# A change to a kernel

A Trainium2 kernel in Tile for eight cores. Each change is traced through the code before it is run; then its result is given, and at the end why.

## The inputs

From the reference program:

~~~python
kernel_name = 'mk_recurrent_d1_jaxref_r4_177763'
_drawn_inputs = setup_float32
def setup_float32(seed: int=0):
    np.random.seed(seed)
    _w = jnp.asarray
    def _L0_attn_setup():
        import jax, jax.numpy as jnp
        import numpy as np
        D_INNER = 512
        D_STATE = 16
        DT_RANK = 128
        BATCH = 2
        SEQLEN = 512
        key = jax.random.key(0)
        ks = jax.random.split(key, 5)
        x = jax.random.normal(ks[0], (BATCH, SEQLEN, D_INNER), dtype=jnp.float32)
        x_proj_w = jax.random.normal(ks[1], (DT_RANK + 2 * D_STATE, D_INNER), dtype=jnp.float32) * (1.0 / np.sqrt(D_INNER))
        dt_proj_w = jax.random.normal(ks[2], (D_INNER, DT_RANK), dtype=jnp.float32) * (1.0 / np.sqrt(DT_RANK))
        dt_proj_b = jax.random.normal(ks[3], (D_INNER,), dtype=jnp.float32) * 0.1
        a_init = jnp.broadcast_to(jnp.arange(1, D_STATE + 1, dtype=jnp.float32)[None, :], (D_INNER, D_STATE))
        A_log = jnp.log(a_init)
        D_param = jnp.ones((D_INNER,), dtype=jnp.float32)
        return {'x': x, 'x_proj_w': x_proj_w, 'dt_proj_w': dt_proj_w, 'dt_proj_b': dt_proj_b, 'A_log': A_log, 'D_param': D_param}
    _L0_attn_in = _L0_attn_setup()
    def _L0_ffn_setup():
        import jax, jax.numpy as jnp
        import numpy as np
        N, S, D = (8, 512, 512)
        O = 512
        E = 8
        K = 2
        key = jax.random.key(0)
        ks = jax.random.split(key, 5)
        scale_in = 1.0 / np.sqrt(D)
        x = jax.random.normal(ks[0], (N, S, D), dtype=jnp.float32)
        gate_w = jax.random.uniform(ks[1], (D, E), dtype=jnp.float32, minval=-scale_in, maxval=scale_in)
        gate_b = jax.random.uniform(ks[2], (E,), dtype=jnp.float32, minval=-scale_in, maxval=scale_in)
        expert_w = jax.random.uniform(ks[3], (E, D, O), dtype=jnp.float32, minval=-scale_in, maxval=scale_in)
        expert_b = jax.random.uniform(ks[4], (E, O), dtype=jnp.float32, minval=-scale_in, maxval=scale_in)
        return {'x': x, 'gate_w': gate_w, 'gate_b': gate_b, 'expert_w': expert_w, 'expert_b': expert_b}
    _L0_ffn_in = _L0_ffn_setup()
    _d = {'L0_attn_x': _L0_attn_in['x'], 'L0_attn_x_proj_w': _L0_attn_in['x_proj_w'], 'L0_attn_dt_proj_w': _L0_attn_in['dt_proj_w'], 'L0_attn_dt_proj_b': _L0_attn_in['dt_proj_b'], 'L0_attn_A_log': _L0_attn_in['A_log'], 'L0_attn_D_param': _L0_attn_in['D_param'], 'L0_ffn_gate_w': _L0_ffn_in['gate_w'], 'L0_ffn_gate_b': _L0_ffn_in['gate_b'], 'L0_ffn_expert_w': _L0_ffn_in['expert_w'], 'L0_ffn_expert_b': _L0_ffn_in['expert_b']}
    _x0 = _d['L0_attn_x']
    _d['L0_attn_x'] = jax.random.normal(jax.random.fold_in(jax.random.key(0), 1), (16, 512, 512), dtype=_x0.dtype)
    del _x0
    return _d
def setup_float32(seed=0):
    import zlib
    import numpy as np
    out = dict(_drawn_inputs(seed))
    spreads = {'L0_attn_D_param': (1.0, 0.2)}
    factors = {}
    for name, (base, spread) in spreads.items():
        noise = np.random.default_rng([zlib.crc32(name.encode()), seed]).standard_normal(out[name].shape)
        drawn = base * np.exp(spread * noise) if base else spread * noise
        out[name] = jnp.asarray(drawn.astype(out[name].dtype))
    for name, factor in factors.items():
        out[name] = (out[name] * factor).astype(out[name].dtype)
    return out
def setup_inputs():
    return {k: jnp.asarray(v).astype(jnp.bfloat16) for k, v in setup_float32(0).items()}
~~~

## The kernel

This version passes the check below.

~~~python
from concourse import mybir, bass
from concourse.masks import make_identity
dt = mybir.dt
ALU = mybir.AluOpType
AF = mybir.ActivationFunctionType
AX = mybir.AxisListType
BF = dt.bfloat16
F32 = dt.float32
EPS = 1e-5
NT = 23
def input_shard_spec():
    return {"L0_attn_x": (("core_a", "core_b", "hbm"), None, None)}
def kernel(tc, ins, outs):
    nc = tc.nc
    x = ins["L0_attn_x"]
    out = outs[0]
    groups = [list(range(8))]
    cm = tc.tile_pool(name="cst", bufs=1)
    cst = cm.__enter__()
    cw = tc.tile_pool(name="wrk", bufs=3)
    wrk = cw.__enter__()
    ce_ = tc.tile_pool(name="early", bufs=1)
    early = ce_.__enter__()
    cp = tc.tile_pool(name="ps", bufs=1, space=bass.MemoryType.PSUM)
    ps = cp.__enter__()
    cd = tc.tile_pool(name="dram", bufs=1, space=bass.MemoryType.DRAM)
    dram = cd.__enter__()
    UNITS = [(0, 1, 0, 2), (1, 1, 0, 2), (2, 2, 0, 1), (2, 2, 1, 1)]
    xs = early.tile([128, 8, 512], BF, name="xs")
    xv = x.rearrange("b (kt p par) d -> par b p kt d", par=2, p=128)
    wxp = early.tile([128, 512], BF, name="wxp")
    wxb = early.tile([32, 512], BF, name="wxb")
    wdt = early.tile([128, 4, 128], BF, name="wdt")
    alog = early.tile([128, 4, 16], BF, name="alog")
    bdt_row = early.tile([1, 512], BF, name="bdt_row")
    dpar_row = early.tile([1, 512], BF, name="dpar_row")
    gw = early.tile([128, 4, 8], BF, name="gw")
    gb_row = early.tile([1, 8], BF, name="gb_row")
    nc.sync.dma_start(out=xs[:, 0:2, :], in_=xv[0, 0])
    nc.scalar.dma_start(out=xs[:, 2:4, :], in_=xv[0, 1])
    nc.sync.dma_start(out=xs[:, 4:6, :], in_=xv[1, 0])
    nc.scalar.dma_start(out=xs[:, 6:8, :], in_=xv[1, 1])
    nc.sync.dma_start(out=gw[:], in_=ins["L0_ffn_gate_w"].rearrange("(c p) e -> p c e", p=128))
    nc.sync.dma_start(out=wxp[:], in_=ins["L0_attn_x_proj_w"][0:128, :])
    nc.sync.dma_start(out=wxb[:], in_=ins["L0_attn_x_proj_w"][128:160, :])
    nc.sync.dma_start(out=wdt[:], in_=ins["L0_attn_dt_proj_w"].rearrange("(c p) r -> p c r", p=128))
    nc.sync.dma_start(out=bdt_row[:], in_=ins["L0_attn_dt_proj_b"][:].unsqueeze(0))
    nc.sync.dma_start(out=gb_row[:], in_=ins["L0_ffn_gate_b"][:].unsqueeze(0))
    nc.sync.dma_start(out=dpar_row[:], in_=ins["L0_attn_D_param"][:].unsqueeze(0))
    nc.sync.dma_start(out=alog[:], in_=ins["L0_attn_A_log"].rearrange("(c p) n -> p c n", p=128))
    ident = cst.tile([128, 128], BF, name="ident")
    make_identity(nc, ident[:])
    ones = cst.tile([128, 128], BF, name="ones")
    nc.vector.memset(ones[:], 1.0)
    mhalf = cst.tile([128, 8], F32, name="mhalf")
    nc.vector.memset(mhalf[:], -0.5)
    zeros = early.tile([128, 512], BF, name="zeros")
    nc.vector.memset(zeros[:], 0.0)
    xsl = dram.tile([NT * 128, 512], BF, name="xsl")
    ysl = dram.tile([NT * 128, 512], BF, name="ysl")
    def zfill(i0, i1):
        nc.sync.dma_start(out=xsl[i0 * 128:i1 * 128, :].rearrange("(i p) d -> p i d", p=128),
                          in_=zeros[:].unsqueeze(1).broadcast_to([128, i1 - i0, 512]))
    zfill(0, NT)
    dcat = cst.tile([128, 4, 3, 512], BF, name="dcat")
    nc.vector.memset(dcat[:, :, 2, :].rearrange("p c (b k) -> p c b k", b=2)[:, :, :, 0:1], 1e30)
    duo = cst.tile([128, 4, 2, 258], BF, name="duo")
    nc.vector.memset(duo[:, :, :, 0:1], 0.0)
    tri = early.tile([128, 128], BF, name="tri")
    nc.gpsimd.affine_select(out=tri[:], in_=ones[:], compare_op=ALU.is_gt, fill=0.0, base=0, pattern=[[1, 128]], channel_multiplier=-1)
    iota8 = early.tile([128, 8], F32, name="iota8")
    nc.gpsimd.iota(iota8[:], pattern=[[1, 8]], base=0, channel_multiplier=0, allow_small_or_imprecise_dtypes=True)
    iotaT = early.tile([128, NT], F32, name="iotaT")
    nc.gpsimd.iota(iotaT[:], pattern=[[1, NT]], base=0, channel_multiplier=0, allow_small_or_imprecise_dtypes=True)
    iotaP = early.tile([128, 1], F32, name="iotaP")
    nc.gpsimd.iota(iotaP[:], pattern=[[0, 1]], base=0, channel_multiplier=1, allow_small_or_imprecise_dtypes=True)
    am = cst.tile([128, 4, 16], F32, name="am")
    pg = ps.tile([128, 8, 8], F32, name="pg", tag="y", bufs=1)
    xTs = {}
    wxpT = early.tile([128, 4, 160], BF, name="wxpT")
    wdtT = early.tile([128, 512], BF, name="wdtT")
    mv = early.tile([128, 8, 2], F32, name="mv")
    stt = early.tile([128, 8, 6], F32, name="stt")
    rstd = early.tile([128, 8], F32, name="rstd")
    nmr = early.tile([128, 8], F32, name="nmr")
    xn = cst.tile([128, 8, 512], BF, name="xn")
    xnT = cst.tile([128, 4, 1024], BF, name="xnT")
    dtT = early.tile([128, 1024], BF, name="dtT")
    bcT = early.tile([32, 1024], BF, name="bcT")
    scr = dram.tile([32, 1024], BF, name="scr")
    cols = cst.tile([128, 24], F32, name="cols")
    be = cst.tile([128, 16, 512], BF, name="be")
    ce = cst.tile([128, 16, 512], BF, name="ce")
    co = cst.tile([128, 16, 512], BF, name="co")
    bct = cst.tile([128, 8, 32], F32, name="bct")
    dut = cst.tile([128, 8, 512], BF, name="dut")
    diagB = cst.tile([128, 4, 16, 128], BF, name="diagB")
    diagD = cst.tile([128, 4, 128], BF, name="diagD")
    diagS = cst.tile([128, 4, 128], BF, name="diagS")
    k2 = lambda ap: ap.rearrange("p (b k) -> p b k", b=2)
    ACP = nc.scalar.copy
    VCP = nc.vector.tensor_copy
    def gate_tr(t, eng):
        pt = ps.tile([128, 4, 128], BF, name="ptx", tag="m", bufs=3)
        for c in range(4):
            nc.tensor.transpose(pt[:, c, :], xs[:, t, c * 128:(c + 1) * 128], ident[:])
        xT = early.tile([128, 4, 128], BF, name="xT", bufs=3)
        eng(xT[:], pt[:])
        xTs[t] = xT
    def gate_mm(t):
        for c in range(4):
            nc.tensor.matmul(pg[:, t, :], xTs[t][:, c, :], gw[:, c, :], start=(t == 0 and c == 0), stop=(t == 7 and c == 3))
    def keep_warm(n):
        pw = ps.tile([128, 512], F32, name="pw", tag="u", bufs=3)
        for i in range(n):
            nc.tensor.matmul(pw[:], ones[:], zeros[:], start=True, stop=True)
    def tr_wxp():
        pt = ps.tile([128, 4, 160], BF, name="ptw", tag="m", bufs=3)
        for c in range(4):
            nc.tensor.transpose(pt[:, c, 0:128], wxp[:, c * 128:(c + 1) * 128], ident[:])
            nc.tensor.transpose(pt[:, c, 128:160], wxb[:, c * 128:(c + 1) * 128], ident[0:32, 0:32])
        ACP(wxpT[:], pt[:])
    def tr_wdt():
        pt = ps.tile([128, 512], BF, name="ptd", tag="m", bufs=3)
        for c in range(4):
            nc.tensor.transpose(pt[:, c * 128:(c + 1) * 128], wdt[:, c, :], ident[:])
        ACP(wdtT[:], pt[:])
    def pcol():
        pc = ps.tile([128, 512], F32, name="pcol", tag="m", bufs=3)
        for c in range(4):
            nc.tensor.matmul(pc[:, c:c + 1], bdt_row[0:1, c * 128:(c + 1) * 128], ones[0:1, 0:1], start=(c == 0), stop=False)
        for c in range(4):
            nc.tensor.matmul(pc[:, 4 + c:5 + c], dpar_row[0:1, c * 128:(c + 1) * 128], ones[0:1, 0:1], start=False, stop=False)
        for c in range(4):
            nc.tensor.matmul(pc[:, 8:16], ones[:], gw[:, c, :], start=False, stop=False)
        nc.tensor.matmul(pc[:, 16:24], ones[0:1, :], gb_row[:], start=False, stop=True)
        ACP(cols[:], pc[:, 0:24])
    def stat_a(h0):
        sl = slice(h0, h0 + 4)
        nc.vector.tensor_scalar(rstd[:, sl], mv[:, sl, 1], EPS, None, ALU.add)
        nc.gpsimd.tensor_tensor(rstd[:, sl], rstd[:, sl], mhalf[:, sl], ALU.pow)
    def stat_b(h0):
        sl = slice(h0, h0 + 4)
        nc.vector.scalar_tensor_tensor(nmr[:, sl], mv[:, sl, 0], -1.0, rstd[:, sl], ALU.mult, ALU.mult)
    def norm(t):
        nc.vector.tensor_scalar(xn[:, t, :], xs[:, t, :], rstd[:, t:t + 1], nmr[:, t:t + 1], ALU.mult, ALU.add)
    def xn_tr(t, eng):
        pt = ps.tile([128, 4, 128], BF, name="ptx", tag="m", bufs=3)
        for c in range(4):
            nc.tensor.transpose(pt[:, c, :], xn[:, t, c * 128:(c + 1) * 128], ident[:])
        eng(xnT[:, :, t * 128:(t + 1) * 128], pt[:])
    def proj_dt(par, eng):
        sl = slice(par * 512, par * 512 + 512)
        pm = ps.tile([128, 512], F32, name="pdt", tag="u", bufs=3)
        for c in range(4):
            nc.tensor.matmul(pm[:], wxpT[:, c, 0:128], xnT[:, c, sl], start=(c == 0), stop=(c == 3))
        eng(dtT[:, sl], pm[:])
    def proj_bc(par, eng):
        sl = slice(par * 512, par * 512 + 512)
        pm = ps.tile([128, 512], F32, name="pbc", tag="u", bufs=3)
        for c in range(4):
            nc.tensor.matmul(pm[0:32, :], wxpT[:, c, 128:160], xnT[:, c, sl], start=(c == 0), stop=(c == 3))
        eng(bcT[:, sl], pm[0:32, :])
        nc.sync.dma_start(out=scr[:, sl], in_=bcT[:, sl])
    def bcast(n0, n1):
        nsl = slice(n0, n1)
        nc.sync.dma_start(out=be[:, nsl, :], in_=scr[n0:n1, 511:1023].partition_broadcast(128))
        nc.sync.dma_start(out=co[:, nsl, :], in_=scr[16 + n0:16 + n1, 512:1024].partition_broadcast(128))
        nc.sync.dma_start(out=ce[:, nsl, :], in_=scr[16 + n0:16 + n1, 0:512].partition_broadcast(128))
    def tr_bc():
        pb = ps.tile([128, 8, 32], BF, name="pbct", tag="m", bufs=3)
        for t in range(8):
            nc.tensor.transpose(pb[:, t, :], bcT[:, t * 128:(t + 1) * 128], ident[0:32, 0:32])
        VCP(bct[:], pb[:])
    def soft(c):
        for par in range(2):
            pm = ps.tile([128, 512], F32, name="pdl", tag="u", bufs=3)
            nc.tensor.matmul(pm[:], wdtT[:, c * 128:(c + 1) * 128], dtT[:, par * 512:par * 512 + 512], start=True, stop=True)
            nc.scalar.activation(dcat[:, c, par, :], pm[:], AF.Softplus, bias=cols[:, c:c + 1])
    dues = {}
    def prep_a(c):
        nc.vector.tensor_tensor(k2(dcat[:, c, 2, :])[:, :, 1:256], k2(dcat[:, c, 0, :])[:, :, 1:256],
                                k2(dcat[:, c, 1, :])[:, :, 0:255], ALU.add)
        due = wrk.tile([128, 512], BF, name="due", bufs=1)
        dues[c] = due
        nc.vector.tensor_tensor(due[:], dcat[:, c, 0, :], xnT[:, c, 0:512], ALU.mult)
        nc.vector.tensor_tensor(duo[:, c, :, 1:257], k2(dcat[:, c, 1, :]), k2(xnT[:, c, 512:1024]), ALU.mult)
    def prep_b(c, eng):
        pt = ps.tile([128, 4, 128], BF, name="ptu", tag="m", bufs=3)
        for k in range(4):
            nc.tensor.transpose(pt[:, k, :], dues[c][:, k * 128:(k + 1) * 128], ident[:])
        eng(dut[:, 0:4, c * 128:(c + 1) * 128], pt[:])
    def prep_odd(c, eng):
        pt = ps.tile([128, 4, 128], BF, name="ptu", tag="m", bufs=3)
        for k in range(4):
            nc.tensor.transpose(pt[:, k, :], duo[:, c, k // 2, 1 + (k % 2) * 128:129 + (k % 2) * 128], ident[:])
        eng(dut[:, 4:8, c * 128:(c + 1) * 128], pt[:])
    def mk_diag(q, nv):
        for i in range(8):
            n, k = q * 2 + i // 4, i % 4
            if i >= nv:
                nc.scalar.activation(diagB[:, k, n, :], ident[:], AF.Copy, scale=bct[:, k, n:n + 1])
            else:
                nc.vector.tensor_scalar(diagB[:, k, n, :], ident[:], bct[:, k, n:n + 1], None, ALU.mult)
    GRP = [(u, q) for u in range(4) for q in range(8)]
    NG = len(GRP)
    st8 = [dict() for _ in range(NG)]
    yt = {}
    def blk(u, i):
        c0, ncn, b0, nb = UNITS[u]
        if ncn == 1:
            return i, c0, i
        return b0 * 2 + i % 2, c0 + i // 2, (i % 2) * 2 + i // 2
    def bc4(u, a, nsl):
        c0, ncn, b0, nb = UNITS[u]
        v = a[:, nsl, :].rearrange("p n (b k) -> p n b k", b=2)
        if ncn == 2:
            v = v[:, :, b0:b0 + 1, :].broadcast_to([128, 2, 2, 256])
        return v
    f4 = lambda ap: ap.rearrange("p n (b k) -> p n b k", b=2)
    def exps(i, js=(0, 1)):
        u, q = GRP[i]
        c0, ncn, b0, nb = UNITS[u]
        if 0 in js:
            st8[i]["E"] = wrk.tile([128, 3, 2, 512], BF, name="E")
        E = st8[i]["E"]
        for j in js:
            n = q * 2 + j
            if ncn == 1:
                ii = [nc.scalar.activation(E[:, :, j, :], dcat[:, c0, :, :], AF.Exp, scale=am[:, c0, n:n + 1])]
            else:
                ii = [nc.scalar.activation(E[:, :, j, s * 256:(s + 1) * 256], dcat[:, c0 + s, :, b0 * 256:(b0 + 1) * 256],
                                           AF.Exp, scale=am[:, c0 + s, n:n + 1]) for s in range(2)]
    def mulG(i):
        u, q = GRP[i]
        G = wrk.tile([128, 2, 512], BF, name="G")
        st8[i]["G"] = G
        nc.gpsimd.tensor_tensor(f4(G[:]), bc4(u, co, slice(q * 2, q * 2 + 2)), f4(st8[i]["E"][:, 1]), ALU.mult)
    def mulTa(i):
        u, q = GRP[i]
        c0, ncn, b0, nb = UNITS[u]
        t1 = wrk.tile([128, 2, 512], BF, name="t1", bufs=2)
        st8[i]["t1"] = t1
        if ncn == 1:
            du = duo[:, c0, :, 0:256]
        else:
            du = duo[:, c0:c0 + 2, b0, 0:256]
        nc.vector.tensor_tensor(f4(t1[:]), bc4(u, be, slice(q * 2, q * 2 + 2)), du.unsqueeze(1).broadcast_to([128, 2, 2, 256]), ALU.mult)
    def mulTb(i):
        t1 = st8[i]["t1"]
        nc.vector.tensor_tensor(t1[:], t1[:], st8[i]["E"][:, 0], ALU.mult)
    def udiag(i, j):
        u, q = GRP[i]
        up = ps.tile([128, 512], F32, name="u", tag="u", bufs=3)
        st8[i]["u", j] = up
        for m in range(4):
            k, c, _ = blk(u, m)
            nc.tensor.matmul(up[:, m * 128:(m + 1) * 128], dut[:, k, c * 128:(c + 1) * 128], diagB[:, k, q * 2 + j, :],
                             start=(m == 0), stop=False)
    def uident(i, j):
        nc.tensor.matmul(st8[i]["u", j][:], ident[:], st8[i]["t1"][:, j, :], start=False, stop=True)
    def scan(i, j):
        if j == 0:
            st8[i]["h"] = wrk.tile([128, 2, 512], BF, name="h", bufs=2)
        nc.vector.tensor_tensor_scan(st8[i]["h"][:, j, :], st8[i]["E"][:, 2, j, :], st8[i]["u", j][:], 0.0, ALU.mult, ALU.add)
    def mulPe(i):
        nc.vector.tensor_tensor(st8[i]["G"][:], st8[i]["G"][:], st8[i]["h"][:], ALU.mult)
    def mulPo(i):
        u, q = GRP[i]
        po = wrk.tile([128, 2, 512], BF, name="po")
        st8[i]["po"] = po
        eng = nc.vector if i in DVE_PO else nc.gpsimd
        eng.tensor_tensor(f4(po[:]), bc4(u, ce, slice(q * 2, q * 2 + 2)), f4(st8[i]["h"][:]), ALU.mult)
    def start_y(u):
        y = ps.tile([128, 8, 128], F32, name="y", tag="y", bufs=1)
        yt[u] = y
        for par in range(2):
            for m in range(4):
                k, c, o = blk(u, m)
                t = par * 4 + k
                nc.tensor.matmul(y[:, par * 4 + o, :], xnT[:, c, t * 128:(t + 1) * 128], diagD[:, c, :], start=(m == 0), stop=False)
        for m in range(4):
            k, c, o = blk(u, m)
            nc.tensor.matmul(y[:, 4 + o, :], diagS[:, k, :], dut[:, 4 + k, c * 128:(c + 1) * 128], start=False, stop=False)
    def yacc(i):
        u, q = GRP[i]
        if q == 0:
            start_y(u)
        y = yt[u]
        for j in range(2):
            for par in range(2):
                src = st8[i]["G"] if par else st8[i]["po"]
                for m in range(4):
                    _, _, o = blk(u, m)
                    nc.tensor.matmul(y[:, par * 4 + o, :], src[:, j, m * 128:(m + 1) * 128], ident[:], start=False,
                                     stop=(q == 7 and j == 1 and m == 3))
    lg = early.tile([128, 8, 8], F32, name="lg")
    lt = early.tile([128, 8, 8], F32, name="lt")
    B88 = [128, 8, 8]
    bt = lambda ap: ap.unsqueeze(1).broadcast_to(B88)
    be_ = lambda ap: ap.unsqueeze(2).broadcast_to(B88)
    mx = early.tile([128, 8, 8], F32, name="mx")
    ix = early.tile([128, 8, 8], dt.uint32, name="ix")
    ixf = early.tile([128, 2, 8], F32, name="ixf")
    oh = early.tile([128, 2, 8, 8], F32, name="oh")
    sel = early.tile([128, 9, 8], BF, name="sel")
    nc.vector.memset(sel[:, 8, :], 0.0)
    o8 = early.tile([128, 8], F32, name="o8")
    nc.vector.memset(o8[:], 1.0)
    pr = ps.tile([128, 9, 8], F32, name="pr", tag="m", bufs=3)
    ci = early.tile([128, 2, 8], dt.int32, name="ci")
    ntl = early.tile([128, 8], F32, name="ntl")
    incl = early.tile([128, 8], F32, name="incl")
    sb8 = early.tile([128, 8], F32, name="sb8")
    S = early.tile([128, 8, 8], F32, name="S")
    slot = cst.tile([128, 2, 8], dt.int32, name="slot")
    sk = early.tile([128, 2, 8, 8], F32, name="sk")
    sf = early.tile([128, 2, 8], F32, name="sf")
    ge = early.tile([8, NT, 8], F32, name="ge")
    ef = early.tile([8, NT], F32, name="ef")
    eid = cst.tile([1, NT], dt.int32, name="eid")
    ohT = cst.tile([8, NT], BF, name="ohT")
    bcp = early.tile([128, 4, 16], F32, name="bcp")
    bcs = early.tile([128, 4], F32, name="bcs")
    def route_a():
        nc.vector.tensor_tensor(lg[:], pg[:], be_(rstd[:]), ALU.mult)
        nc.vector.tensor_tensor(lt[:], bt(cols[:, 8:16]), be_(nmr[:]), ALU.mult)
        nc.vector.tensor_tensor(lt[:], lt[:], bt(cols[:, 16:24]), ALU.add)
        nc.vector.tensor_tensor(lg[:], lg[:], lt[:], ALU.add)
        for t in range(8):
            nc.vector.max(mx[:, t, :], lg[:, t, :])
        for t in range(8):
            nc.vector.max_index(ix[:, t, :], mx[:, t, :], lg[:, t, :])
        nc.vector.tensor_copy(ixf[:], ix[:, :, 0:2].rearrange("p t k -> p k t"))
        for k in range(2):
            nc.vector.tensor_tensor(oh[:, k], bt(iota8[:]), be_(ixf[:, k, :]), ALU.is_equal)
        nc.vector.tensor_tensor(sel[:, 0:8], oh[:, 0], oh[:, 1], ALU.add)
    def route_pe():
        nc.tensor.matmul(pr[:], tri[:], sel[:], start=True, stop=False)
        for t in range(8):
            nc.tensor.matmul(pr[:, t + 1:9, :], ones[:], sel[:, t:t + 1, :].broadcast_to([128, 8 - t, 8]), start=False, stop=(t == 7))
    def route_b():
        V = nc.vector
        V.tensor_scalar(ci[:, 0], pr[:, 8, :], 127.0, None, ALU.add)
        V.tensor_scalar(diagD[:, 0, :], ident[:], cols[:, 4:5], None, ALU.mult)
        V.tensor_scalar(ci[:, 1], ci[:, 0], 7, None, ALU.logical_shift_right)
        V.tensor_scalar(diagD[:, 1, :], ident[:], cols[:, 5:6], None, ALU.mult)
        V.tensor_copy(ntl[:], ci[:, 1])
        V.tensor_scalar(diagD[:, 2, :], ident[:], cols[:, 6:7], None, ALU.mult)
        V.tensor_tensor_scan(incl[:], o8[:], ntl[:], 0.0, ALU.mult, ALU.add)
        V.tensor_scalar(diagD[:, 3, :], ident[:], cols[:, 7:8], None, ALU.mult)
        V.tensor_tensor(sb8[:], incl[:], ntl[:], ALU.subtract)
        V.tensor_tensor(bcp[:], bct[:, 4:8, 0:16], bct[:, 4:8, 16:32], ALU.mult)
        V.scalar_tensor_tensor(S[:], bt(sb8[:]), 128.0, pr[:, 0:8, :], ALU.mult, ALU.add)
        V.reduce_sum(bcs[:], bcp[:], axis=AX.X)
        for k in range(2):
            V.tensor_tensor(sk[:, k], S[:], oh[:, k], ALU.mult)
        V.tensor_scalar(diagS[:, 0, :], ident[:], bcs[:, 0:1], None, ALU.mult)
        for k in range(2):
            V.reduce_sum(sf[:, k], sk[:, k], axis=AX.X)
        V.tensor_scalar(diagS[:, 1, :], ident[:], bcs[:, 1:2], None, ALU.mult)
        V.tensor_copy(slot[:], sf[:])
    def route_c():
        V = nc.vector
        V.tensor_tensor(ge[:], iotaT[0:8, :].unsqueeze(2).broadcast_to([8, NT, 8]), incl[0:8, :].unsqueeze(1).broadcast_to([8, NT, 8]), ALU.is_ge)
        V.tensor_scalar(diagS[:, 2, :], ident[:], bcs[:, 2:3], None, ALU.mult)
        V.reduce_sum(ef[:], ge[:], axis=AX.X)
        V.tensor_scalar(diagS[:, 3, :], ident[:], bcs[:, 3:4], None, ALU.mult)
        V.tensor_scalar(ef[:], ef[:], 7.0, None, ALU.min)
        V.tensor_copy(eid[:], ef[0:1, :])
        V.tensor_scalar(ohT[:], ef[:], iotaP[0:8, 0:1], None, ALU.is_equal)
    ms = tc.manual_schedule()
    ms.__enter__()
    warm = early.tile([128, 1], BF, name="warm")
    nc.scalar.activation(warm[:], ones[:, 0:1], AF.Exp)
    keep_warm(4)
    for t in range(4):
        gate_tr(t, ACP)
        keep_warm(1)
        if t > 0:
            gate_mm(t - 1)
    tr_wxp()
    gate_mm(3)
    gate_tr(4, ACP)
    keep_warm(2)
    tr_wdt()
    gate_mm(4)
    keep_warm(3)
    nc.scalar.activation(am[:], alog[:], AF.Exp)
    for t in range(8):
        nc.vector.bn_stats(stt[:, t, :], xs[:, t, :])
        if t > 0:
            nc.vector.bn_aggr(mv[:, t - 1, :], stt[:, t - 1, :])
        if t == 4:
            stat_a(0)
    stat_b(0)
    nc.vector.bn_aggr(mv[:, 7, :], stt[:, 7, :])
    norm(0)
    stat_a(4)
    for t in range(1, 4):
        norm(t)
    for t in range(4):
        xn_tr(t, ACP)
    pcol()
    stat_b(4)
    for t in range(4, 8):
        norm(t)
    xn_tr(4, VCP)
    xn_tr(5, ACP)
    xn_tr(6, VCP)
    xn_tr(7, ACP)
    nc.scalar.activation(warm[:], ones[:, 0:1], AF.Softplus)
    proj_dt(0, ACP)
    proj_bc(0, VCP)
    proj_dt(1, ACP)
    proj_bc(1, VCP)
    bcast(0, 2)
    bcast(2, 4)
    for q in range(1, 4):
        bcast(q * 4, q * 4 + 4)
    for t in range(5, 8):
        gate_tr(t, VCP)
        if t == 6:
            soft(0)
        if t > 5:
            gate_mm(t - 1)
    tr_bc()
    gate_mm(7)
    soft(1)
    route_a()
    nc.vector.tensor_scalar(am[:], am[:], -1.0, None, ALU.mult)
    prep_a(0)
    soft(2)
    route_pe()
    soft(3)
    prep_b(0, VCP)
    route_b()
    mk_diag(0, 8)
    mulTa(0)
    exps(0)
    udiag(0, 0)
    udiag(0, 1)
    route_c()
    def scatter(t):
        for k in range(2):
            ii = nc.gpsimd.indirect_dma_start(out=xsl[:, :], out_offset=bass.IndirectOffsetOnAxis(ap=slot[:, k, t:t + 1], axis=0),
                                              in_=xn[:, t, :], in_offset=None)
            tc.declare_no_dep(ii.ins, group="scatter", reason="the slots of all tokens are distinct")
            tc.add_to_no_dep_group("scatter", ii.ins)
    ce_.__exit__(None, None, None)
    cl = tc.tile_pool(name="late", bufs=1)
    late = cl.__enter__()
    wex = late.tile([128, 8, 4, 512], BF, name="wex")
    web = cst.tile([8, 512], BF, name="web")
    def load_wex(e):
        nc.sync.dma_start(out=wex[:, e], in_=ins["L0_ffn_expert_w"][e].rearrange("(c p) o -> p c o", p=128))
    nc.sync.dma_start(out=web[:], in_=ins["L0_ffn_expert_b"][:, :])
    xgs = {}
    def load_xg(i):
        xg = wrk.tile([128, 2, 512], BF, name="xg", bufs=4)
        i1 = min(NT, i + 2)
        nc.sync.dma_start(out=xg[:, 0:i1 - i, :], in_=xsl[i * 128:i1 * 128, :].rearrange("(i p) d -> p i d", p=128))
        xgs[i] = xgs[i + 1] = xg
    moe = {}
    def moe_a(i):
        xg = xgs[i]
        pt = ps.tile([128, 4, 128], BF, name="ptg", tag="m", bufs=3)
        for c in range(4):
            nc.tensor.transpose(pt[:, c, :], xg[:, i % 2, c * 128:(c + 1) * 128], ident[:])
        xgT = wrk.tile([128, 4, 128], BF, name="xgT", bufs=2)
        moe[i] = xgT
        nc.scalar.copy(xgT[:], pt[:])
    def moe_b(i):
        e = nc.tensor.value_load(eid[0:1, i:i + 1], min_val=0, max_val=7)
        z = ps.tile([128, 512], F32, name="z", tag="m", bufs=3)
        nc.tensor.matmul(z[:], ohT[:, i:i + 1].broadcast_to([8, 128]), web[:], start=True, stop=False)
        for c in range(4):
            nc.tensor.matmul(z[:], moe[i][:, c, :], wex[:, bass.ds(e, 1), c, :], start=False, stop=(c == 3))
        moe[i] = z
    def moe_c(i):
        r = wrk.tile([128, 512], BF, name="r", bufs=2)
        nc.scalar.activation(r[:], moe[i][:], AF.Relu)
        nc.sync.dma_start(out=ysl[i * 128:(i + 1) * 128, :], in_=r[:])
    yks = {}
    def gather(t):
        yk = wrk.tile([128, 2, 512], BF, name="yk", tag="xg", bufs=4)
        yks[t] = yk
        for k in range(2):
            nc.gpsimd.indirect_dma_start(out=yk[:, k], out_offset=None, in_=ysl[:, :],
                                         in_offset=bass.IndirectOffsetOnAxis(ap=slot[:, k, t:t + 1], axis=0))
    g = xn
    def combine_a(t):
        yk = yks[t]
        nc.vector.tensor_tensor(yk[:, 0], yk[:, 0], yk[:, 1], ALU.add)
        nc.scalar.activation(yk[:, 1], yk[:, 0], AF.Tanh, scale=0.25)
    def combine_b(t):
        yk = yks[t]
        nc.vector.scalar_tensor_tensor(g[:, t, :], yk[:, 1], 1.0, yk[:, 0], ALU.add, ALU.mult)
    ysb = cst.tile([128, 8, 256], BF, name="ysb")
    def evac_y(u):
        nc.scalar.activation(ysb[:, :, u * 128:(u + 1) * 128], yt[u][:], AF.Copy, scale=0.25)
    net = {}
    def open_net(sems):
        if "ev" not in net:
            cl.__exit__(None, None, None)
            net["pool"] = tc.tile_pool(name="late2", bufs=1)
            lp = net["pool"].__enter__()
            net["ev"] = [lp.tile([128, 8, 1024], BF, name=f"every{i}") for i in range(2)]
        else:
            net["cm"].__exit__(None, None, None)
        net["cm"] = tc.collective(replica_groups=groups, shared_outs=[e[:] for e in net["ev"]], sems=sems)
        net["cc"] = net["cm"].__enter__()
    ov = out.rearrange("(r b) (kt p par) d -> r par b p kt d", r=8, par=2, p=128)
    def bcast_out(i, ev, piece):
        cc = net["cc"]
        inc = cc.remote_dma_broadcast_einops(ev, piece.rearrange("p t d -> p (t d)"), remote_sem=cc.sems[i],
                                             repeat="R p f -> S p R f")
        cc.wait_inc(cc.sems[i], inc, acquire=[ev])
    def send01():
        csl = slice(0, 256)
        for par in range(2):
            bcast_out(par, net["ev"][par][:], ysb[:, par * 4:par * 4 + 4, :])
        for par in range(2):
            for r in range(8):
                nc.sync.dma_start(out=ov[r, par, :, :, :, csl].rearrange("b p kt d -> p (b kt) d"),
                                  in_=net["ev"][par][:, r, :].rearrange("p (k d) -> p k d", d=256))
    def send_b(b, piece):
        csl = slice(256, 512)
        ev = net["ev"][b]
        if b == 0:
            bcast_out(0, ev[:], piece)
        else:
            for par in range(2):
                bcast_out(1 + par, ev[:, :, par * 512:par * 512 + 512], piece[:, par * 2:par * 2 + 2, :])
        for par in range(2):
            for r in range(8):
                eng = nc.scalar if b == 1 and r % 2 else nc.sync
                eng.dma_start(out=ov[r, par, b, :, :, csl],
                              in_=ev[:, r, par * 512:par * 512 + 512].rearrange("p (k d) -> p k d", d=256))
    xrs = {}
    xvo = x.rearrange("b (kt p par) d -> par p b kt d", par=2, p=128)
    def load_x(key, csl, bsl):
        nb = bsl.stop - bsl.start
        w = csl.stop - csl.start
        xr = wrk.tile([128, 4 * nb, w], BF, name=f"xr{key}", bufs=1)
        xrs[key] = xr
        for par in range(2):
            for b in range(nb):
                o = par * 2 * nb + b * 2
                nc.sync.dma_start(out=xr[:, o:o + 2, :], in_=xvo[par, :, bsl.start + b, :, csl])
    def finish01():
        csl = slice(0, 256)
        xr = xrs[0]
        nc.vector.tensor_tensor(ysb[:], ysb[:], g[:, :, csl], ALU.mult)
        nc.vector.tensor_tensor(ysb[:], ysb[:], xr[:], ALU.add)
        send01()
    pre_x = {}
    pieces = {}
    def evac_b():
        piece = wrk.tile([128, 4, 256], BF, name="piece", bufs=1)
        pieces[2] = piece
        nc.scalar.activation(piece[:], yt[2][:].rearrange("p (t s) d -> p t (s d)", s=2), AF.Copy, scale=0.25)
    def finish_b(u):
        b0 = UNITS[u][2]
        csl = slice(256, 512)
        xr = xrs[1 + b0]
        if u == 2:
            piece = pieces[2][:]
        else:
            piece = wrk.tile([128, 2, 512], BF, name="pc3", tag="xg", bufs=4)[:].rearrange("p t (k d) -> p (t k) d", d=256)
        y4 = yt[u][:].rearrange("p (t s) d -> p t (s d)", s=2)
        for par in range(2):
            s = slice(par * 2, par * 2 + 2)
            t0 = par * 4 + b0 * 2
            if u == 2:
                nc.vector.tensor_tensor(piece[:, s, :], piece[:, s, :], g[:, t0:t0 + 2, csl], ALU.mult)
            else:
                nc.vector.scalar_tensor_tensor(piece[:, s, :], y4[:, s, :], 0.25, g[:, t0:t0 + 2, csl], ALU.mult, ALU.mult)
        nc.vector.tensor_tensor(piece, piece, xr[:], ALU.add)
        send_b(b0, piece)
    hooks = {i: [] for i in range(NG)}
    hookA = {i: [] for i in range(NG)}
    hookB = {i: [] for i in range(NG)}
    for i in range(4):
        hooks[i] += [lambda e=i: load_wex(2 * e), lambda e=i: load_wex(2 * e + 1)]
    for i in range(6):
        hooks[i].append(lambda q=i + 2: mk_diag(q, 3))
    hooks[0].append(lambda: prep_odd(0, ACP))
    for t in range(3, 8):
        hooks[(t - 3) // 2].append(lambda t=t: scatter(t))
    for c in range(1, 4):
        hooks[4 * c].append(lambda c=c: prep_a(c))
        hookA[4 * c + 1].append(lambda c=c: prep_b(c, ACP))
        hookA[4 * c + 2].append(lambda c=c: prep_odd(c, ACP))
    hooks[2].append(lambda: load_xg(0))
    for i in range(NT):
        it = 3 + i // 2 if i < 6 else 6 + int((i - 6) / 1.65)
        if i % 2 == 0 and i + 2 < NT:
            hooks[it].append(lambda i=i: load_xg(i + 2))
        hookA[it].append(lambda i=i: moe_a(i))
        hookB[it + 1].append(lambda i=i: moe_b(i))
        hookA[it + 1].insert(0, lambda i=i: moe_c(i))
    hooks[13] += [lambda: load_x(0, slice(0, 256), slice(0, 2)), lambda: load_x(1, slice(256, 512), slice(0, 1)),
                  lambda: load_x(2, slice(256, 512), slice(1, 2))]
    for t in range(8):
        hooks[17 + t // 2].append(lambda t=t: gather(t))
        hooks[18 + t // 2].append(lambda t=t: combine_a(t))
        hookB[20 + t // 2].append(lambda t=t: combine_b(t))
    hooks[18].append(lambda: open_net(2))
    hooks[23].append(finish01)
    hooks[28].append(lambda: open_net(3))
    hooks[28].append(lambda: finish_b(2))
    DVE_PO = {0, 1, 2, 17, 18, 19, 20}
    mulTb(0)
    uident(0, 0)
    uident(0, 1)
    scatter(0)
    mulTa(1)
    exps(1)
    scatter(1)
    mulG(0)
    scatter(2)
    mk_diag(1, 4)
    for i in range(NG):
        nx = i + 1 < NG
        scan(i, 0)
        if nx:
            mulG(i + 1)
            udiag(i + 1, 0)
            mulTb(i + 1)
        for f in hookB[i]:
            f()
        scan(i, 1)
        if i + 2 < NG:
            mulTa(i + 2)
            exps(i + 2)
        mulPe(i)
        mulPo(i)
        if i > 0:
            yacc(i - 1)
            if GRP[i - 1] in ((0, 7), (1, 7)):
                evac_y(GRP[i - 1][0])
            if GRP[i - 1] == (2, 7):
                evac_b()
        if nx:
            uident(i + 1, 0)
            udiag(i + 1, 1)
            uident(i + 1, 1)
        for f in hookA[i]:
            f()
        for f in hooks[i]:
            f()
    yacc(NG - 1)
    finish_b(3)
    ms.__exit__(None, None, None)
    net["cm"].__exit__(None, None, None)
    for m in (cd, cp, net["pool"], cw, cm):
        m.__exit__(None, None, None)
~~~

## The check

Each version is built for the chip and then run in the instruction-level simulator with its race detector on. The run must end, and the outputs must be finite and agree with the reference within bounds. A version can fail by a data race, a semaphore race, a deadlock, NaN or inf, wrong values, a read of memory that it has not written, or a refusal by the build. The simulator fills memory that was never written with NaN and refuses most reads of bytes that still belong to an earlier tile. Tile gives a tile its slot at its first write; tiles of one tag take their slots in the order in which the code first writes them, while other ready work may be reordered; a deadlock over slots is found when the kernel is built.

## Change 1, to the kernel above

~~~diff
--- before.py
+++ after.py
@@ -416,8 +416,6 @@
     proj_bc(1, VCP)
     bcast(0, 2)
     bcast(2, 4)
-    for q in range(1, 4):
-        bcast(q * 4, q * 4 + 4)
     for t in range(5, 8):
         gate_tr(t, VCP)
         if t == 6:
@@ -581,8 +579,11 @@
     hooks = {i: [] for i in range(NG)}
     hookA = {i: [] for i in range(NG)}
     hookB = {i: [] for i in range(NG)}
-    for i in range(4):
-        hooks[i] += [lambda e=i: load_wex(2 * e), lambda e=i: load_wex(2 * e + 1)]
+    hooks[0].append(lambda: bcast(4, 8))
+    hooks[3].append(lambda: bcast(8, 12))
+    hooks[5].append(lambda: bcast(12, 16))
+    for e in range(8):
+        hooks[1 + e // 3].append(lambda e=e: load_wex(e))
     for i in range(6):
         hooks[i].append(lambda q=i + 2: mk_diag(q, 3))
     hooks[0].append(lambda: prep_odd(0, ACP))
@@ -592,9 +593,9 @@
         hooks[4 * c].append(lambda c=c: prep_a(c))
         hookA[4 * c + 1].append(lambda c=c: prep_b(c, ACP))
         hookA[4 * c + 2].append(lambda c=c: prep_odd(c, ACP))
-    hooks[2].append(lambda: load_xg(0))
+    hooks[3].append(lambda: load_xg(0))
     for i in range(NT):
-        it = 3 + i // 2 if i < 6 else 6 + int((i - 6) / 1.65)
+        it = 5 + int(i / 1.8)
         if i % 2 == 0 and i + 2 < NT:
             hooks[it].append(lambda i=i: load_xg(i + 2))
         hookA[it].append(lambda i=i: moe_a(i))
@@ -603,14 +604,14 @@
     hooks[13] += [lambda: load_x(0, slice(0, 256), slice(0, 2)), lambda: load_x(1, slice(256, 512), slice(0, 1)),
                   lambda: load_x(2, slice(256, 512), slice(1, 2))]
     for t in range(8):
-        hooks[17 + t // 2].append(lambda t=t: gather(t))
-        hooks[18 + t // 2].append(lambda t=t: combine_a(t))
-        hookB[20 + t // 2].append(lambda t=t: combine_b(t))
-    hooks[18].append(lambda: open_net(2))
-    hooks[23].append(finish01)
-    hooks[28].append(lambda: open_net(3))
-    hooks[28].append(lambda: finish_b(2))
-    DVE_PO = {0, 1, 2, 17, 18, 19, 20}
+        hooks[19 + t // 2].append(lambda t=t: gather(t))
+        hooks[20 + t // 2].append(lambda t=t: combine_a(t))
+        hookB[22 + t // 2].append(lambda t=t: combine_b(t))
+    hooks[19].append(lambda: open_net(2))
+    hooks[25].append(finish01)
+    hooks[29].append(lambda: open_net(3))
+    hooks[29].append(lambda: finish_b(2))
+    DVE_PO = {0, 1, 2, 19, 20, 21, 22}
     mulTb(0)
     uident(0, 0)
     uident(0, 1)
~~~

### Trace

1. The diff in order.
 - Hunk 1 drops `bcast(4,8)`, `bcast(8,12)` and `bcast(12,16)` from the prologue. These were sync DMAs from DRAM `scr` into `be`, `co` and `ce`.
 - Hunk 2 puts those calls in `hooks[0]`, `hooks[3]` and `hooks[5]`, and spreads `load_wex` over `hooks[1..3]`.
 - Hunk 3 moves `load_xg(0)` to `hooks[3]` and sets `it = 5 + int(i / 1.8)` for the expert work (tags `xg`, `xgT`, `m`, `r`).
 - Hunk 4 delays `gather`, `combine_a`, `combine_b`, both `open_net` calls, `finish01` and `finish_b(2)`, and changes `DVE_PO`.

2. Hunk 1: who still writes `be`? After it, the prologue has `bcast(0, 2)` and `bcast(2, 4)`, so n = 0..3 of `be`, `co` and `ce` are written before the loop. Each `bcast` has three writes: `out=be[:, nsl, :]`, `out=co[:, nsl, :]`, `out=ce[:, nsl, :]`. No other line of the kernel writes these three tiles. Each tile is `[128, 16, 512]` in `cst` with its own name, so n = 4..15 hold whatever the memory held at the start.

3. Hunk 2: when does the loop reach `hooks[0]`? The body for trip i runs `scan(i, 0)`, `mulG(i + 1)`, `udiag`, `mulTb(i + 1)`, `hookB[i]`, `scan(i, 1)`, then `mulTa(i + 2)` and `exps(i + 2)`, then `mulPe`, `mulPo`, `yacc(i - 1)`, the uident group, `hookA[i]`, and last of all `for f in hooks[i]: f()`. Every hook of trip i therefore comes after `mulTa(i + 2)` in the code.

4. Which n does each reader use?
 - `mulTa(i)` takes `u, q = GRP[i]` and reads `bc4(u, be, slice(q * 2, q * 2 + 2))`.
 - `mulG(i)` reads `co` at the same slice.
 - `mulPo(i)` reads `ce` at the same slice.

 `GRP` is `(u, q)` with q running fastest, so GRP[0..7] are (0,0) to (0,7).

5. First trips, by hand.
 - Before the loop, `mulTa(0)` reads `be[:, 0:2]`, `mulTa(1)` reads `be[:, 2:4]`, and `mulG(0)` reads `co[:, 0:2]`. All are written.
 - Trip 0 has `mulG(1)` on `co[:, 2:4]`, which is written. It then calls `mulTa(2)` with q = 2, which reads `be[:, 4:6]`. The only writer of that range is `bcast(4, 8)`, now in `hooks[0]`, at the end of this same trip.

 The read precedes the write in the code.

6. Can the DMA still land first? Tile derives dependencies from the order in which the accesses are traced. With the read traced first, the DMA into `be[:, 4:8]` becomes a write after a read and must wait for the vector instruction. No data dependency makes the vector instruction wait for the DMA. The code is also inside `tc.manual_schedule()`, and nothing printed carries an edge the other way. On each permitted schedule `mulTa(2)` reads the unfilled bytes.

7. Do later trips repeat it?
 - At i = 2, `mulTa(4)` reads `be[:, 8:10]`, while `bcast(8, 12)` is in `hooks[3]`.
 - At i = 3, before that hook, `mulTa(5)` reads `be[:, 10:12]`, and `mulG(4)` (q = 4) reads `co[:, 8:10]`, also unwritten.
 - At i = 4, `mulTa(6)` reads `be[:, 12:14]`, while `bcast(12, 16)` is in `hooks[5]`. At i = 5, `mulTa(7)` reads `be[:, 14:16]` before that hook, and `mulG(6)` reads `co[:, 12:14]`.
 - `mulG(2)` at i = 1 reads `co[:, 4:6]` after `hooks[0]`, so that read alone is fed in time.

 By trip 6 all 16 rows are present, so units 1 to 3 read good data.

8. What does the bad read contain? `be` sits in `cst`, the first pool opened, with bufs=1 and a name of its own, and nothing was placed there earlier. The bytes are never-written memory, NaN in this simulator. `t1 = be * du` would be NaN, pass through `mulTb` and `uident` into the PSUM tile `u`, and then `scan` would carry it along. The cause met first is the read itself, at `mulTa(2)`.

9. Remaining places: weights and scatters. `load_wex(e)` falls in hooks[1] for e = 0..2, hooks[2] for 3..5 and hooks[3] for 6, 7. The first `moe_b` is in `hookB[6]`, after all of them. `scatter(7)` is in `hooks[2]`, and `load_xg(0)` in `hooks[3]` follows it.

10. Hunk 3 by numbers. i = 0, 1 give it = 5; i = 2, 3 give 6; i = 9 gives 10; i = 22 gives 17. `load_xg(i + 2)` sits in `hooks[it]`, and since 2/1.8 exceeds 1, `moe_a(i + 2)` is at least one trip later. The last `moe_b` is `hookB[18]` and the last `moe_c` is `hookA[18]`, which writes the last rows of `ysl`. `gather(0)` is in `hooks[19]`, after it.

11. Hunk 4. `open_net(2)` in `hooks[19]` closes the pool of `wex` after the last `moe_b`. Tag `xg` has 4 slots: `gather(4)` in `hooks[21]` needs the slot that `combine_b(0)` releases in `hookB[22]`. The vector stream before that point in trip 22 needs `mulG` results and scans issued on Pool ahead of `gather(4)`, so no cycle closes. `combine_b(7)` in `hookB[25]` precedes `finish01` in `hooks[25]`. `evac_b` runs at i = 24, ahead of `finish_b(2)` at 29.

12. Weighing. The late hooks hold together. The moved broadcasts do not: `mulTa(2)` consumes `be[:, 4:6]` before `bcast(4, 8)` is issued, on every schedule. The forecast is a read of never-written memory, with NaN as its visible consequence and so the nearest alternative.

Verdict before the run: it reads memory that it has not written, or goes out of bounds (chance of passing: 3 in 100).

### Result

The version read memory that it had not written, or went out of bounds.

~~~text
concourse.bass_interp.WorkerFailure: Worker process crashed during simulation: 1 (exit code 1), 2 (exit code 1), 3 (exit code 1), 4 (exit code 1), 5 (exit code 1), 6 (exit code 1), 7 (exit code 1), 8 (exit code 1)
Worker 1 raised RuntimeError: Attempt to read data for sbuf tensor be_169 (id: 37) accessed memory that's uninitialized
(The other workers' errors are in this exception's `raised`, and on stderr.)
~~~

## Trying a fix

Step 5 found it: worker 1's uninitialized `be_169` is `be`, whose rows 4:6 `mulTa(2)` reads before `bcast(4, 8)`. Step 7 gives the two repeats. Each `bcast` must precede its first `mulTa`: `hookB[0]`, `hooks[1]` and `hooks[3]` supply that and stay inside the loop.

~~~diff
--- before.py
+++ after.py
@@ -580,7 +580,7 @@
     hookA = {i: [] for i in range(NG)}
     hookB = {i: [] for i in range(NG)}
-    hooks[0].append(lambda: bcast(4, 8))
-    hooks[3].append(lambda: bcast(8, 12))
-    hooks[5].append(lambda: bcast(12, 16))
+    hookB[0].append(lambda: bcast(4, 8))
+    hooks[1].append(lambda: bcast(8, 12))
+    hooks[3].append(lambda: bcast(12, 16))
     for e in range(8):
         hooks[1 + e // 3].append(lambda e=e: load_wex(e))
~~~

`bcast(4, 8)` now precedes `mulTa(2)` in trip 0, `bcast(8, 12)` precedes `mulTa(4)` in trip 2, and `bcast(12, 16)` precedes `mulTa(6)` in trip 4; the `co` and `ce` readers come later still. No tile is added. The new risk is a fault further on that the first one hid, in the delayed expert work or the later `open_net` calls; counted by hand, those orders hold. Chance of passing: 88 in 100.

The patched version passed the check.

The run confirms the three new places and shows no second fault; it was a simulator run, and the patched version was not run on a chip. The patch cures the fault by putting each write before its first reader, and gives up part of the deferral: each of the three `bcast` calls is issued earlier than in change 1. A plain `bcast(4, 8)` after `mulTa(1)` and before the loop would also serve. No run tested a later hunk alone.

## Why change 1 failed

The message names `be` but no instruction. Only `mulTa` reads `be`, and `mulTa(2)` is the first in program order to read unwritten bytes of it.

The rule comes from the code and the message: a write issued after a read cannot feed it, and the simulator refuses a read of unwritten bytes such as this vector instruction's. The passing kernel was protected by the prologue loop `bcast(q * 4, q * 4 + 4)`.

A chip would be harmed (not run): the code makes `t1` from whatever SBUF holds there, and that enters the scan.

The trace in hindsight. The forecast was right. Step 5 decided it.

Step 3 says too much with "Every hook of trip i". That holds for `hookA[i]` and `hooks[i]`, but `hookB[i]` comes before `mulTa(i + 2)`, and the patch uses this for `bcast(4, 8)`.

Step 7 is false in saying of `mulG(2)` "that read alone is fed in time". `mulTa(3)` in trip 1 reads `be[:, 6:8]` after `hooks[0]`. `mulG(3)`, `mulG(5)` and `mulG(7)` also follow their writers, as does every `mulPo`.

Step 11 is false where it speaks of "scans issued on Pool": `scan` is `nc.vector.tensor_tensor_scan`, so of the two things it names only the `mulG` results come from Pool.

Apart from the slot cycle of step 11, which would have been found when the kernel was built, steps 9 to 11 are not settled by the failing run. The pass of the patched version agrees with their conclusions, since the patch leaves those later hooks as they were.

To carry over. When loads move from a prologue into per-trip hooks, compare each hook's place within its trip with the earliest reader, counting the pipeline's lookahead: here `mulTa(i + 2)` reads two groups ahead and before `hooks[i]`.
